# Pairwise feature dot products concatenated with sparse and dense columns

A Trainium2 kernel in raw Bass, and a series of changes to it. Each change is traced through the code, then its result is given.

The kernel walks 128 tiles of 128 samples, in groups of SLOTS tiles, each tile held in one slot of row_buf. The sync engine loads the sparse and dense columns of a slot and stores the finished row; the tensor engine transposes each feature into turned_ps, and the vector engine gathers the result into emb_t. The tensor engine then forms the products in gram_ps, the scalar engine copies the diagonal blocks into gram, the vector engine transposes them into gram_rows, and the pool engine packs the upper triangle into row_buf. The buffers emb_t, gram and gram_rows exist twice and alternate with tile parity. Semaphore counts order every hand-over; those the sync engine's refills and stores wait on are stored, dense_loaded and packed.

## The reference

~~~python
import numpy as np
import jax
import jax.numpy as jnp
def _softmax(x, axis=-1):
    return jax.nn.softmax(x, axis=axis)
def _gelu(x):
    return jax.nn.gelu(x, approximate=True)
def _silu(x):
    return jax.nn.silu(x)
def _sigmoid(x):
    return jax.nn.sigmoid(x)
def _layernorm(x, axis=-1, eps=1e-5):
    m = jnp.mean(x, axis=axis, keepdims=True)
    v = jnp.var(x, axis=axis, keepdims=True)
    return (x - m) / jnp.sqrt(v + eps)
def _scatter_add(tgt, idx, src, axis=0):
    return tgt.at[idx].add(src)
def _segment_sum(src, seg, n):
    return jax.ops.segment_sum(src, seg, n)
kernel_name = 'mk_rec_standalone_d1_rec_a5d531'
def setup_inputs(seed: int = 0):
    np.random.seed(seed)
    _w = jnp.asarray
    def _rec_inputs():
        import jax
        import jax.numpy as jnp
        _rk = jax.random.key(seed)
        r_sparse_features = -7.97023e-05 + 0.9999 * jax.random.normal(jax.random.fold_in(_rk, 1), (16384, 3328), jnp.float32)
        r_dense_features = -0.000514642 + 1.00011 * jax.random.normal(jax.random.fold_in(_rk, 2), (16384, 128), jnp.float32)
        return r_sparse_features, r_dense_features
    r_sparse_features, r_dense_features = _rec_inputs()
    def _L0_rec_setup():
        import jax, jax.numpy as jnp
        import numpy as np
        NUM_FEATURES = 26
        EMB_DIM = 128
        BATCH = 16384
        DENSE_DIM = 128
        _IU, _JU = np.triu_indices(NUM_FEATURES, k=1)
        key = jax.random.key(seed)
        k1, k2 = jax.random.split(key)
        sparse_features = jax.random.normal(k1, (BATCH, NUM_FEATURES * EMB_DIM), dtype=jnp.float32)
        dense_features = jax.random.normal(k2, (BATCH, DENSE_DIM), dtype=jnp.float32)
        return {'sparse_features': sparse_features, 'dense_features': dense_features}
    _L0_rec_all = _L0_rec_setup()
    _L0_rec_in = {k: v for k, v in _L0_rec_all.items() if k in ()}
    del _L0_rec_all
    return {
        "r_sparse_features": r_sparse_features,
        "r_dense_features": r_dense_features,
    }
def reference(r_sparse_features, r_dense_features):
    import jax
    import jax.numpy as jnp
    def _L0_rec_ref(sparse_features, dense_features):
        import jax, jax.numpy as jnp
        import numpy as np
        NUM_FEATURES = 26
        EMB_DIM = 128
        BATCH = 16384
        DENSE_DIM = 128
        _IU, _JU = np.triu_indices(NUM_FEATURES, k=1)
        B = sparse_features.shape[0]
        emb = sparse_features.reshape(B, NUM_FEATURES, EMB_DIM)
        gram = jnp.einsum('bfd,bgd->bfg', emb, emb)
        interactions = gram[:, _IU, _JU]
        return jnp.concatenate([sparse_features, interactions, dense_features], axis=1)
    y = _L0_rec_ref(r_sparse_features, r_dense_features)
    return y
_drawn_inputs = setup_inputs
def setup_inputs(seed=0):
    import zlib
    import numpy as np
    out = dict(_drawn_inputs(seed))
    spreads = {}
    factors = {}
    for name, (base, spread) in spreads.items():
        noise = np.random.default_rng([zlib.crc32(name.encode()), seed]).standard_normal(out[name].shape)
        drawn = base * np.exp(spread * noise) if base else spread * noise
        out[name] = jnp.asarray(drawn.astype(out[name].dtype))
    for name, factor in factors.items():
        out[name] = (out[name] * factor).astype(out[name].dtype)
    return out
~~~

## The kernel

This version passes the check below.

~~~python
from contextlib import ExitStack
import concourse.bass as bass
from concourse import mybir
F32 = mybir.dt.float32
ALU = mybir.AluOpType
P = 128
QUAD = 32
NQUAD = P // QUAD
SLOTS = 8
AHEAD = 6
TCHUNK = 8
GCHUNK = 8
BANK = 512
def interactions_kernel(nc, sparse, dense, out):
    batch, sparse_w = sparse.shape
    dense_w = dense.shape[1]
    D = P
    NF = sparse_w // D
    NL = NF - 1
    pairs = NF * NL // 2
    row_w = sparse_w + pairs + dense_w
    tiles = batch // P
    groups = tiles // SLOTS
    assert out.shape[1] == row_w and tiles % SLOTS == 0 and NF <= QUAD
    first_pair = [f * NL - f * (f - 1) // 2 for f in range(NL)]
    tchunks = [(f, min(TCHUNK, NF - f)) for f in range(0, NF, TCHUNK)]
    gchunks = QUAD // GCHUNK
    PER_BANK = GCHUNK // 2
    TC, GC = len(tchunks), gchunks
    assert TC % 2 == 0 and GC % 2 == 0
    sparse_t = sparse.rearrange("(t p) n -> t p n", p=P)
    out_t = out.rearrange("(t p) n -> t p n", p=P)
    dense_t = dense.rearrange("(t p) n -> t p n", p=P)
    with ExitStack() as ctx:
        def sb(name, shape):
            return ctx.enter_context(nc.sbuf_tensor(name, shape, F32))
        def ps(name):
            return ctx.enter_context(nc.psum_tensor(name, [P, 2, BANK], F32))
        def sem(name):
            return ctx.enter_context(nc.semaphore(name))
        row_buf = sb("row_buf", [P, SLOTS, row_w])
        emb_t = [sb(f"emb_t{i}", [P, QUAD, NQUAD, QUAD]) for i in range(2)]
        gram = [sb(f"gram{i}", [P, NL, QUAD]) for i in range(2)]
        gram_rows = [sb(f"gram_rows{i}", [P, NL, QUAD]) for i in range(2)]
        ident = sb("ident", [P, P])
        turned_ps = [ps(f"turned_ps{i}") for i in range(2)]
        gram_ps = [ps(f"gram_ps{i}") for i in range(2)]
        loaded = [sem(f"loaded{k}") for k in range(SLOTS)]
        dense_loaded = [sem(f"dense_loaded{k}") for k in range(SLOTS)]
        stored = [sem(f"stored{k}") for k in range(SLOTS)]
        packed = [sem(f"packed{i}") for i in range(2)]
        pack_begun = sem("pack_begun")
        dense_copied = sem("dense_copied")
        zeroed = sem("zeroed")
        ident_ready = sem("ident_ready")
        turned = sem("turned")
        gathered = [sem(f"gathered{i}") for i in range(2)]
        gram_done = [sem(f"gram_done{i}") for i in range(2)]
        gram_moved = [sem(f"gram_moved{i}") for i in range(2)]
        gram_read = [sem(f"gram_read{i}") for i in range(2)]
        block = ctx.enter_context(nc.Block())
        START = 1
        def earlier(g, u):
            return g * (SLOTS // 2) + u // 2
        @block.sync
        def _(sp):
            def load(g, u, first=False):
                g, u = g + u // SLOTS, u % SLOTS
                if not first:
                    sp.wait_ge(stored[u], 16 * g)
                sp.dma_start(row_buf[:, u, 0:sparse_w], sparse_t[g * SLOTS + u]).then_inc(loaded[u], 16)
                sp.dma_start(row_buf[:, u, sparse_w + pairs:], dense_t[g * SLOTS + u]).then_inc(dense_loaded[u], 16)
            def group(g, first=False, last=False):
                for u in range(SLOTS):
                    sp.wait_ge(packed[u % 2], START + earlier(g, u) + 1)
                    sp.wait_ge(dense_loaded[u], 16 * (g + 1))
                    sp.dma_start(out_t[g * SLOTS + u][:, 0:row_w], row_buf[:, u, :]).then_inc(stored[u], 16)
                    if not (first and u + AHEAD < SLOTS or last and u + AHEAD >= SLOTS):
                        load(g, u + AHEAD)
            for u in range(SLOTS):
                load(0, u, first=True)
            group(0, first=True)
            with sp.Fori(1, groups - 1) as g:
                group(g)
            group(groups - 1, last=True)
            for u in range(SLOTS):
                sp.wait_ge(stored[u], 16 * groups)
        @block.tensor
        def _(pe):
            def turn(g, u, c):
                g, u = g + u // SLOTS, u % SLOTS
                f0, nf = tchunks[c]
                if c == 0:
                    pe.wait_ge(loaded[u], 16 * (g + 1))
                pe.wait_ge(gathered[c % 2], START + (g * SLOTS + u) * (TC // 2) + c // 2)
                for j in range(nf):
                    f = f0 + j
                    at = turned_ps[c % 2][:, j // 4, (j % 4) * P:(j % 4 + 1) * P]
                    last = nc.tensor.transpose(at, row_buf[:, u, f * D:(f + 1) * D], ident[:, :])
                last.then_inc(turned, 1)
            def products(g, u, c):
                emb = emb_t[u % 2]
                if c == 0:
                    for b in range(2):
                        pe.wait_ge(gathered[b], START + (g * SLOTS + (u + 1)) * (TC // 2))
                pe.wait_ge(gram_moved[c % 2], START + (g * SLOTS + u) * (GC // 2) + c // 2)
                for j in range(GCHUNK):
                    q = c * GCHUNK + j
                    n = NQUAD * NL
                    at = gram_ps[c % 2][:, j // PER_BANK, (j % PER_BANK) * n:(j % PER_BANK + 1) * n]
                    last = nc.tensor.matmul(at, emb[:, q, :, :].rearrange("d i f -> d (i f)"), emb[:, q, :, 0:NL], start=True, stop=True)
                last.then_inc(gram_done[u % 2], 1)
            def group(g, last):
                for u in range(SLOTS):
                    for c in range(max(TC, GC)):
                        if c < TC and not (last and u == SLOTS - 1):
                            turn(g, u + 1, c)
                        if c < GC:
                            products(g, u, c)
            for i in range(2):
                pe.sem_inc(gram_done[i], START)
            pe.wait_ge(ident_ready, 1)
            for c in range(TC):
                turn(0, 0, c)
            with pe.Fori(0, groups - 1) as g:
                group(g, False)
            group(groups - 1, True)
        @block.vector
        def _(dve):
            def gather(g, u, c):
                f0, nf = tchunks[c]
                dst = emb_t[u % 2][:, :, :, f0:f0 + nf].rearrange("d q i f -> d i q f")
                src = turned_ps[c % 2][:, :, :].rearrange("d a (b i q) -> d i q (a b)", b=4, i=NQUAD)[:, :, :, 0:nf]
                if c == 0:
                    dve.wait_ge(gram_done[u % 2], START + earlier(g, u) * GC)
                dve.wait_ge(turned, (g * SLOTS + u) * TC + (c + 1))
                nc.vector.tensor_copy(dst, src).then_inc(gathered[c % 2], 1)
            def turn_blocks(g, u):
                for b in range(2):
                    dve.wait_ge(gram_moved[b], START + (g * SLOTS + (u + 1)) * (GC // 2))
                dve.wait_ge(packed[u % 2], START + earlier(g, u))
                nc.vector.transpose(gram_rows[u % 2][:, :, :], gram[u % 2][:, :, :]).then_inc(gram_read[u % 2], 1)
            def group(g, last):
                for u in range(SLOTS):
                    if not (last and u == SLOTS - 1):
                        for c in range(TC):
                            gather(g + (u + 1) // SLOTS, (u + 1) % SLOTS, c)
                    turn_blocks(g, u)
            for i in range(2):
                dve.sem_inc(gathered[i], START)
                dve.sem_inc(gram_read[i], START)
                nc.vector.memset(emb_t[i][:, :, :, NF:], 0.0).then_inc(zeroed, 1)
            for c in range(TC):
                gather(0, 0, c)
            with dve.Fori(0, groups - 1) as g:
                group(g, False)
            group(groups - 1, True)
        @block.scalar
        def _(act):
            for i in range(2):
                act.sem_inc(gram_moved[i], START)
            with act.Fori(0, groups) as g:
                for u in range(SLOTS):
                    for c in range(GC):
                        act.wait_ge(gram_done[u % 2], START + earlier(g, u) * GC + (c + 1))
                        if c == 0:
                            act.wait_ge(gram_read[u % 2], START + earlier(g, u))
                        for i in range(NQUAD):
                            part = slice(i * QUAD, (i + 1) * QUAD)
                            src = gram_ps[c % 2][part, :, 0:PER_BANK * NQUAD * NL].rearrange(
                                "g b (q i f) -> g b q i f", q=PER_BANK, i=NQUAD)[:, :, :, i, :]
                            dst = gram[u % 2][part, :, c * GCHUNK:(c + 1) * GCHUNK].rearrange(
                                "g f (b q) -> g b q f", b=2)
                            last = nc.scalar.copy(dst, src)
                        last.then_inc(gram_moved[c % 2], 1)
        @block.gpsimd
        def _(pool):
            for i in range(2):
                pool.sem_inc(packed[i], START)
            nc.gpsimd.memset(ident[:], 0.0).then_inc(zeroed, 1)
            pool.wait_ge(zeroed, 3)
            nc.gpsimd.affine_select(out=ident[:], in_=ident[:], compare_op=ALU.not_equal, fill=1.0,
                                    base=0, pattern=[[-1, P]], channel_multiplier=1).then_inc(ident_ready, 1)
            with pool.Fori(0, groups) as g:
                for u in range(SLOTS):
                    pool.wait_ge(gram_read[u % 2], START + earlier(g, u) + 1)
                    pool.sem_inc(pack_begun, 1)
                    for f in range(NL):
                        at = sparse_w + first_pair[f]
                        last = nc.gpsimd.tensor_copy(row_buf[:, u, at:at + NL - f],
                                                     gram_rows[u % 2][:, f, f + 1:NF])
                    last.then_inc(packed[u % 2], 1)
_OUT = (16384, 3781)
def kernel(r_sparse_features, r_dense_features):
    import numpy as np
    import concourse.bacc as bacc
    from concourse.bass_utils import run_bass_kernel_spmd
    nc = bacc.Bacc("TRN2", target_bir_lowering=False, num_devices=1)
    arrays = {"sparse_dram": np.ascontiguousarray(r_sparse_features),
              "dense_dram": np.ascontiguousarray(r_dense_features)}
    args = [nc.dram_tensor(n, a.shape, F32, kind="ExternalInput").ap() for n, a in arrays.items()]
    out = nc.dram_tensor("out_dram", _OUT, F32, kind="ExternalOutput").ap()
    interactions_kernel(nc, *args, out)
    r = run_bass_kernel_spmd(nc, [arrays], core_ids=[0])
    return r.results[0]["out_dram"]
~~~

## The check

Each version is built for the chip and then run in the instruction-level simulator with its race detector on. The run must end, and the outputs must be finite and agree with the reference within bounds. A version can fail by a data race (a PSUM bank conflict among them), a semaphore race, a deadlock, NaN or inf, wrong values, a read of memory that it has not written, or a refusal by the build. The simulator fills memory that was never written with NaN and refuses most reads of bytes that still belong to an earlier tile.

## Change 1, to the kernel above

~~~diff
--- before.py
+++ after.py
@@ -18,10 +18,10 @@
     NF = sparse_w // D
     NL = NF - 1
     pairs = NF * NL // 2
-    row_w = sparse_w + pairs + dense_w
+    row_w = sparse_w + pairs
     tiles = batch // P
     groups = tiles // SLOTS
-    assert out.shape[1] == row_w and tiles % SLOTS == 0 and NF <= QUAD
+    assert out.shape[1] == row_w + dense_w and tiles % SLOTS == 0 and NF <= QUAD
     first_pair = [f * NL - f * (f - 1) // 2 for f in range(NL)]
     tchunks = [(f, min(TCHUNK, NF - f)) for f in range(0, NF, TCHUNK)]
     gchunks = QUAD // GCHUNK
@@ -30,7 +30,8 @@
     assert TC % 2 == 0 and GC % 2 == 0
     sparse_t = sparse.rearrange("(t p) n -> t p n", p=P)
     out_t = out.rearrange("(t p) n -> t p n", p=P)
-    dense_t = dense.rearrange("(t p) n -> t p n", p=P)
+    dense_g = dense.rearrange("(g b) n -> g b n", g=groups)
+    out_g = out.rearrange("(g b) n -> g b n", g=groups)
     with ExitStack() as ctx:
         def sb(name, shape):
             return ctx.enter_context(nc.sbuf_tensor(name, shape, F32))
@@ -46,7 +47,6 @@
         turned_ps = [ps(f"turned_ps{i}") for i in range(2)]
         gram_ps = [ps(f"gram_ps{i}") for i in range(2)]
         loaded = [sem(f"loaded{k}") for k in range(SLOTS)]
-        dense_loaded = [sem(f"dense_loaded{k}") for k in range(SLOTS)]
         stored = [sem(f"stored{k}") for k in range(SLOTS)]
         packed = [sem(f"packed{i}") for i in range(2)]
         pack_begun = sem("pack_begun")
@@ -69,14 +69,13 @@
                 if not first:
                     sp.wait_ge(stored[u], 16 * g)
                 sp.dma_start(row_buf[:, u, 0:sparse_w], sparse_t[g * SLOTS + u]).then_inc(loaded[u], 16)
-                sp.dma_start(row_buf[:, u, sparse_w + pairs:], dense_t[g * SLOTS + u]).then_inc(dense_loaded[u], 16)
             def group(g, first=False, last=False):
                 for u in range(SLOTS):
                     sp.wait_ge(packed[u % 2], START + earlier(g, u) + 1)
-                    sp.wait_ge(dense_loaded[u], 16 * (g + 1))
                     sp.dma_start(out_t[g * SLOTS + u][:, 0:row_w], row_buf[:, u, :]).then_inc(stored[u], 16)
                     if not (first and u + AHEAD < SLOTS or last and u + AHEAD >= SLOTS):
                         load(g, u + AHEAD)
+                sp.dma_start(out_g[g][:, row_w:], dense_g[g]).then_inc(dense_copied, 16)
             for u in range(SLOTS):
                 load(0, u, first=True)
             group(0, first=True)
@@ -85,6 +84,7 @@
             group(groups - 1, last=True)
             for u in range(SLOTS):
                 sp.wait_ge(stored[u], 16 * groups)
+            sp.wait_ge(dense_copied, 16 * groups)
         @block.tensor
         def _(pe):
             def turn(g, u, c):
@@ -150,6 +150,7 @@
                 dve.sem_inc(gathered[i], START)
                 dve.sem_inc(gram_read[i], START)
                 nc.vector.memset(emb_t[i][:, :, :, NF:], 0.0).then_inc(zeroed, 1)
+            dve.wait_ge(zeroed, 2)
             for c in range(TC):
                 gather(0, 0, c)
             with dve.Fori(0, groups - 1) as g:
@@ -185,10 +186,18 @@
                 for u in range(SLOTS):
                     pool.wait_ge(gram_read[u % 2], START + earlier(g, u) + 1)
                     pool.sem_inc(pack_begun, 1)
-                    for f in range(NL):
+                    rows = gram_rows[u % 2][:, :, :].rearrange("s f g -> s (f g)")
+                    for f in range(0, NL, 2):
+                        n = min(2, NL - f)
                         at = sparse_w + first_pair[f]
-                        last = nc.gpsimd.tensor_copy(row_buf[:, u, at:at + NL - f],
-                                                     gram_rows[u % 2][:, f, f + 1:NF])
+                        dst = row_buf[:, u, at:at + n * (NL - f)].rearrange("s (r g) -> s r g", r=n)
+                        start = f * QUAD + f + 1
+                        src = rows[:, start:start + (n - 1) * (QUAD + 1) + NL - f]
+                        if n == 2:
+                            src = rows[:, start:start + 2 * (QUAD + 1)].rearrange("s (r g) -> s r g", r=2)[:, :, 0:NL - f]
+                            last = nc.gpsimd.tensor_copy(dst, src)
+                        else:
+                            last = nc.gpsimd.tensor_copy(dst[:, 0, :], src)
                     last.then_inc(packed[u % 2], 1)
 _OUT = (16384, 3781)
 def kernel(r_sparse_features, r_dense_features):
~~~

The change moves the dense columns out of row_buf into one DRAM-to-DRAM copy per group counted by dense_copied, adds a vector wait on zeroed, and makes the pool copy two rows of gram_rows per tensor_copy. Two things are to be checked: whether each row_buf pair column holds its own product when the slot is stored, and whether every out_g copy has landed before sp ends.

For even f below 24 the pool copy takes `NL - f` words from each of rows f and f + 1 of gram_rows, 33 words apart. Row f gives columns f + 1 to 25. Row f + 1 gives one word too many, which lands on `first_pair[f + 2]`. The copy for f + 2 then overwrites it on the same partitions, with no wait or drain between the two copies. Row 24 is copied alone, so taken in program order all 325 columns hold. `dense_copied` gains 16 in each of 16 groups and sp waits for 256, so every copy has landed.

The third place is `dve.wait_ge(zeroed, 2)`. Three memsets raise `zeroed` by 1: emb_t[0] and emb_t[1] on the vector engine, ident on pool, which waits for nothing first. The value 2 can mean both emb_t, or ident and emb_t[0] with emb_t[1] unfinished, so the wait is a semaphore race. A chip would not be harmed: pool waits for 3 before `ident_ready`, which pe needs before any matmul, and gather writes only columns below NF.

Verdict: it fails with a semaphore race.

Result: the version failed with a semaphore race.

~~~text
SemaphoreRace: DVE (I-1489) waits for semaphore $120 zeroed >= 2, which can be met by Pool (I-2102) (incremented it to 1), DVE (I-1483) (incremented it to 2) and also by DVE (I-1483) (incremented it to 2), DVE (I-1486) (incremented it to 3): on hardware the wait may pass after either.
~~~

## Change 2, to the kernel above

~~~diff
--- before.py
+++ after.py
@@ -18,10 +18,10 @@
     NF = sparse_w // D
     NL = NF - 1
     pairs = NF * NL // 2
-    row_w = sparse_w + pairs + dense_w
+    row_w = sparse_w + pairs
     tiles = batch // P
     groups = tiles // SLOTS
-    assert out.shape[1] == row_w and tiles % SLOTS == 0 and NF <= QUAD
+    assert out.shape[1] == row_w + dense_w and tiles % SLOTS == 0 and NF <= QUAD
     first_pair = [f * NL - f * (f - 1) // 2 for f in range(NL)]
     tchunks = [(f, min(TCHUNK, NF - f)) for f in range(0, NF, TCHUNK)]
     gchunks = QUAD // GCHUNK
@@ -30,7 +30,8 @@
     assert TC % 2 == 0 and GC % 2 == 0
     sparse_t = sparse.rearrange("(t p) n -> t p n", p=P)
     out_t = out.rearrange("(t p) n -> t p n", p=P)
-    dense_t = dense.rearrange("(t p) n -> t p n", p=P)
+    dense_g = dense.rearrange("(g b) n -> g b n", g=groups)
+    out_g = out.rearrange("(g b) n -> g b n", g=groups)
     with ExitStack() as ctx:
         def sb(name, shape):
             return ctx.enter_context(nc.sbuf_tensor(name, shape, F32))
@@ -46,7 +47,6 @@
         turned_ps = [ps(f"turned_ps{i}") for i in range(2)]
         gram_ps = [ps(f"gram_ps{i}") for i in range(2)]
         loaded = [sem(f"loaded{k}") for k in range(SLOTS)]
-        dense_loaded = [sem(f"dense_loaded{k}") for k in range(SLOTS)]
         stored = [sem(f"stored{k}") for k in range(SLOTS)]
         packed = [sem(f"packed{i}") for i in range(2)]
         pack_begun = sem("pack_begun")
@@ -69,14 +69,13 @@
                 if not first:
                     sp.wait_ge(stored[u], 16 * g)
                 sp.dma_start(row_buf[:, u, 0:sparse_w], sparse_t[g * SLOTS + u]).then_inc(loaded[u], 16)
-                sp.dma_start(row_buf[:, u, sparse_w + pairs:], dense_t[g * SLOTS + u]).then_inc(dense_loaded[u], 16)
             def group(g, first=False, last=False):
                 for u in range(SLOTS):
                     sp.wait_ge(packed[u % 2], START + earlier(g, u) + 1)
-                    sp.wait_ge(dense_loaded[u], 16 * (g + 1))
                     sp.dma_start(out_t[g * SLOTS + u][:, 0:row_w], row_buf[:, u, :]).then_inc(stored[u], 16)
                     if not (first and u + AHEAD < SLOTS or last and u + AHEAD >= SLOTS):
                         load(g, u + AHEAD)
+                sp.dma_start(out_g[g][:, row_w:], dense_g[g]).then_inc(dense_copied, 16)
             for u in range(SLOTS):
                 load(0, u, first=True)
             group(0, first=True)
@@ -85,6 +84,7 @@
             group(groups - 1, last=True)
             for u in range(SLOTS):
                 sp.wait_ge(stored[u], 16 * groups)
+            sp.wait_ge(dense_copied, 16 * groups)
         @block.tensor
         def _(pe):
             def turn(g, u, c):
~~~

The change takes the dense columns out of row_buf, drops dense_loaded, and copies them from dense_g to out_g once per group, with a final wait on dense_copied. Two things are to be checked: whether the out_t stores and the out_g copies together write every output column exactly once, and whether dense_copied reaching 16 * groups means that all those copies have landed.

`row_w` is now 3328 + 325 = 3653. Each `out_t` store writes columns 0 to 3652 of 128 rows, and 128 stores cover all 16384 rows. Each `out_g` copy writes columns 3653 to 3780 of 1024 rows, and 16 groups cover the same rows. Inside row_buf, `load` fills columns 0 to 3327 and the 25 pool copies fill 25 + 24 + ... + 1 = 325 more. The store waits for `packed`, which follows from the products, hence from the transposes that waited for `loaded[u]`. Every output column is written once, from complete data.

`group` runs for group 0, for 14 trips of `sp.Fori(1, groups - 1)` and for group 15, so 16 copies each add 16 to `dense_copied`, 256 in all. The Trainium skill's "DMA: Bandwidth & Descriptors" warns that copies in flight on one semaphore mix their partial counts. Here the only wait asks for 256, the whole sum, which is reached when every copy has posted its full 16. All copies have then landed.

Verdict: it passes the check.

Result: the version passed the check.

## Change 3, on top of change 2

~~~diff
--- before.py
+++ after.py
@@ -6,8 +6,8 @@
 P = 128
 QUAD = 32
 NQUAD = P // QUAD
-SLOTS = 8
-AHEAD = 6
+SLOTS = 4
+AHEAD = 3
 TCHUNK = 8
 GCHUNK = 8
 BANK = 512
@@ -150,6 +150,7 @@
                 dve.sem_inc(gathered[i], START)
                 dve.sem_inc(gram_read[i], START)
                 nc.vector.memset(emb_t[i][:, :, :, NF:], 0.0).then_inc(zeroed, 1)
+            dve.wait_ge(zeroed, 2)
             for c in range(TC):
                 gather(0, 0, c)
             with dve.Fori(0, groups - 1) as g:
~~~

The change sets SLOTS to 4 and AHEAD to 3, and makes the vector engine wait for zeroed to reach 2 before its first gather. Two things are to be checked: whether the padding columns of both emb_t buffers are zero before products reads them, given every engine that raises zeroed, and whether each row_buf slot is refilled only after its stored[u] count covers the previous store.

Columns NF to 31 of emb_t[0] and emb_t[1] are cleared by two vector memsets, each adding 1 to `zeroed`. Pool adds 1 as well, with `nc.gpsimd.memset(ident[:], 0.0).then_inc(zeroed, 1)`, and before that memset it only increments `packed`. The three increments come from two engines with no order between them. `dve.wait_ge(zeroed, 2)` can be met by both emb_t memsets, or by ident and emb_t[0] while emb_t[1] is still being cleared. The value 2 does not identify what has finished, so this wait is a semaphore race.

A chip would not be harmed. Pool waits for 3 before the `affine_select` that raises `ident_ready`, pe waits for `ident_ready` before any matmul, and `gather` writes only columns 0 to 25.

The refills hold with 32 groups of four slots. `load` waits for `stored[u]` to reach 16 * g, which is 16 for each of the g earlier stores of that slot, and with AHEAD at 3 the newest of them was issued one step before. The version fails at the `zeroed` wait.

Verdict: it fails with a semaphore race.

Result: the version failed with a semaphore race.

~~~text
SemaphoreRace: DVE (I-807) waits for semaphore $112 zeroed >= 2, which can be met by Pool (I-1132) (incremented it to 1), DVE (I-801) (incremented it to 2) and also by DVE (I-801) (incremented it to 2), DVE (I-804) (incremented it to 3): on hardware the wait may pass after either.
~~~
